# A change to a kernel

A Trainium2 kernel in raw Bass. Each change is traced through the code before it is run; then its result is given, and at the end why.

## The inputs

From the reference program:

~~~python
kernel_name = 'mk_prb_d1_jaxref_r8_6bd542'
~~~

The reference program's inputs, by name, type and shape:

~~~text
L0_attn_x: float32 [8, 512, 128]
L0_attn_delta: float32 [128, 2, 1]
L0_attn_alpha: float32 [128, 2, 1]
L0_attn_beta: float32 [128, 2, 1]
L0_attn_gamma: float32 [128, 2]
L0_attn_omega: float32 [128]
L0_ffn_Wg: float32 [4, 128, 4]
L0_ffn_bg: float32 [4, 4]
L0_ffn_W1: float32 [4, 128, 512]
L0_ffn_b1: float32 [4, 512]
L0_ffn_W2: float32 [4, 512, 128]
L0_ffn_b2: float32 [4, 128]
~~~

## The kernel

This version passes the check below. Parts that the changes do not touch are left out, as marked.

~~~python
from contextlib import ExitStack
from collections import namedtuple
import concourse.bass as bass
from concourse import mybir
F32 = mybir.dt.float32
F32R = mybir.dt.float32r
BF16 = mybir.dt.bfloat16
I32 = mybir.dt.int32
ALU = mybir.AluOpType
ACT = mybir.ActivationFunctionType
AX_X = mybir.AxisListType.X
P = 128
E = 4
R = 4
FC = 4
BLK = 512
HALF = 256
TILES = 4
GROUPS = 2
NB = 4
NT = NB * TILES
GT = NB * BLK
# ... lines 23 to 29 left out
TR = 4
RW = 133
ID_COL = 128
GATE_COL = 129
LN_EPS = 1e-05
# ... lines 35 to 51 stand in the diff
    for p, (g, r) in enumerate(PHASES):
        first.append(len(jobs))
        if p == 0:
            jobs += [Job(p, g, "D", i, i // E, i % E, BLK, i) for i in range(NB * E)]
        else:
            for turn, name in enumerate(LAST_JOBS if p == LAST else SORTED_JOBS):
                full, i = name[0] == "F", int(name[1])
                jobs.append(Job(p, g, name[0], i, i // 2 if full else None, None, BLK if full else HALF, turn))
    return jobs, first
JOBS, FIRST = job_list()
DENSE = FIRST[1]
NJ = len(JOBS)
STEPS = FC * NJ
# ... lines 65 to 90 stand in the diff
ACT_LATER = 4
DVE_LATER = 3
# ... lines 93 to 99 stand in the diff
S_TURN = {("N", 0): 0} | {name: n + 1 for n, name in enumerate(S_AT)}
L_AT = {name: place + 2 for name, place in S_AT.items() if name[0] in "NP"}
# ... lines 102 to 110 stand in the diff
        if gate.key[:-1] == name[:-1] and gate.key[-1] <= name[-1] < gate.key[-1] + gate.nb:
            return n
# ... lines 113 to 121 stand in the diff
for _p in SORT_GATE:
    MISC += [(RANK_AT[_p], 1, "ranks", _p), (RANK_AT[_p] + 3, 0, "places", _p), (ORDER_AT[_p], 1, "order", _p),
             (ORDER_AT[_p] + 3, 0, "pick", _p), (JOBS_AT[_p], 1, "jobs", _p), (JOBS_AT[_p] + 3, 0, "table", _p)]
# ... lines 125 to 136 stand in the diff
FIRST_NUMBER = 9
IN_TURN = (0, 1, 6, 7, 2, 3, 4, 5)
TABLE_STEPS = 7
def ema_and_routed_ffn_kernel(nc, x, delta, alpha, beta, gamma, omega, Wg, bg, W1, b1, W2, b2, out):
    B, T, H = x.shape
    F = W1.shape[2]
    N = delta.shape[1]
    EMA_SCALE = (1.0 / N) ** 0.5
    ROWS = E * FC + E + 1
    assert (B, T, H, F, N) == (GROUPS * NB, BLK, P, FC * P, 2)
# ... lines 147 to 149 left out
    with ExitStack() as ctx:
        def sb(name, shape, dt=F32):
            return ctx.enter_context(nc.sbuf_tensor(name, shape, dt))
        def ps(name, shape):
            return ctx.enter_context(nc.psum_tensor(name, shape, F32))
        def sem(name):
            return ctx.enter_context(nc.semaphore(name))
        x_tok = sb("x_tok", [P, B * TILES, H])
        xn_T = sb("xn_T", [P, B * T])
        state = [sb(f"state{g}", [P, GT]) for g in range(GROUPS)]
        cur_hi = [sb(f"cur_hi{g}", [P, GT], F32R) for g in range(GROUPS)]
        cur_lo = [sb(f"cur_lo{g}", [P, GT], F32R) for g in range(GROUPS)]
# ... lines 162 to 179 left out
        weighted = sb("weighted", [P, TR, BLK])
# ... lines 181 to 205 left out
        ident_i = [sb(f"ident_i{g}", [P, NT], I32) for g in range(GROUPS)]
# ... lines 207 to 220 left out
        bn = sb("bn", [P, B * TILES, 6])
        mv = sb("mv", [P, B * TILES, 2])
        var_eps = sb("var_eps", [P, B * TILES])
        half_bits = sb("half_bits", [P, B * TILES], I32)
        newton = sb("newton", [P, B * TILES])
        rstd = sb("rstd", [P, B * TILES])
        ema_in = sb("ema_in", [P, 4, N])
        ema_e = sb("ema_e", [P, 2, N])
        ema_s = sb("ema_s", [P, 2, N])
        ema_pa = sb("ema_pa", [P, N])
# ... lines 231 to 242 stand in the diff
        spare = ps("spare", [P, BLK])
        misc = ps("misc", [P, BLK])
        logit_ps = [misc[:, g * NT * 2 * E:(g + 1) * NT * 2 * E].rearrange("p (t s e) -> p t s e", s=2, e=E)
                    for g in range(GROUPS)]
        rank_ps = misc[:, 256:256 + CLASSES * NT]
# ... lines 248 to 251 left out
        omega_col = cols[:, E * FC + E:ROWS]
# ... lines 253 to 261 left out
        job_b_in = [sem(f"job_b_in{n}") for n in range(WR)]
        gate_bc_in = [sem(f"gate_bc_in{n}") for n in range(GR)]
        gate_rows_out = sem("gate_rows_out")
        zero_gate_out = sem("zero_gate_out")
# ... lines 266 to 272 stand in the diff
        consts = sem("consts")
        table_consts = sem("table_consts")
        row_consts = sem("row_consts")
        stats = sem("stats")
# ... lines 277 to 286 left out
        ema_chain = sem("ema_chain")
        q_ready = sem("q_ready")
# ... lines 289 to 297 left out
        spare_full = sem("spare_full")
        spare_free = sem("spare_free")
# ... lines 300 to 320 left out
        ema_step = sem("ema_step")
        pre_tanh_done = sem("pre_tanh_done")
        def wait(eng, s, value):
            if value > 0:
                eng.wait_ge(s, value)
        def block_cols(b):
            return slice(b * BLK, (b + 1) * BLK)
        def tiles_of(b, nb=1):
            return slice(b * TILES, (b + nb) * TILES)
# ... lines 330 to 351 left out
        def _(sp):
# ... lines 353 to 355 left out
            sp.dma_start(x_tok[:, 0:TILES, :], x_v[:, 0]).then_inc(x_in[0], 16)
            load_w2(0)
            sp.dma_start(x_tok[:, tiles_of(1), :], x_v[:, 1]).then_inc(x_in[1], 16)
            for e in range(1, E):
                sp.dma_start(w1_raw[:, e], W1[e]).then_inc(w1_in[e], 16)
                load_w2(e)
            sp.wait_ge(side_in, 48)
# ... lines 363 to 370 left out
            def job_weights(j):
                job = JOBS[j]
                n = (j - DENSE) % WR
                if j == FIRST[job.p]:
                    sp.wait_ge(table_ready, 3 * job.p)
                k = job.i if job.kind == "F" else 8 + job.i
                e = from_table(job.p, k, E - 1)
                if j == DENSE:
                    sp.wait_ge(w_lo, 2 * E)
                    sp.wait_ge(b_ready, 2)
                if j >= DENSE + WR:
                    sp.wait_ge(z_full, FC * (j - WR + 1))
# ... lines 383 to 385 left out
                if j >= DENSE + WR:
                    sp.wait_ge(y_full, j - WR + 1)
                sp.dma_start(w_job[:, n, 2 * F:4 * F].bitcast(F32),
                             w_all[:, bass.ds(e, 1), 2 * F:4 * F].rearrange("p o f -> p (o f)").bitcast(F32)
                             ).then_inc(job_w2_in[n], 16)
                if j >= DENSE + WR:
                    sp.wait_ge(combined, j - WR + 1)
                sp.dma_start(b_job[:, n, :], b_all[:, bass.ds(e, 1), :].rearrange("p o f -> p (o f)")
                             ).then_inc(job_b_in[n], 16)
            def gates_out(name):
                n = G_EVENTS.index(name)
                b0, nb = (name[2], 1) if name[1] == 0 else (0, NB)
                sp.wait_ge(spare_free, T_TURN[name] + 1)
                for b in range(b0, b0 + nb):
                    k = (b - b0) * TILES
                    sp.dma_start(gate_rows[PHASES[name[1]][0]][b * E * BLK:(b + 1) * E * BLK]
                                 .rearrange("(e t p) -> t e p", e=E, p=P),
                                 gate_T[k:k + TILES, :].rearrange("t (e p) -> t e p", e=E)).then_inc(gate_rows_out, 16)
                sp.wait_ge(gate_rows_out, 16 * gate_stores(n))
            def broadcast_gate(j):
                job = JOBS[j]
                wait(sp, combined, j - GR + 1)
                if job.kind == "D":
                    start = (job.b * E + job.e) * BLK
                elif job.kind == "F":
                    start = from_table(job.p, 23 + job.i, ZERO_GATE - BLK)
                else:
                    start = from_table(job.p, 18 + job.i, ZERO_GATE)
# ... lines 414 to 425 stand in the diff
                    job_weights(j)
                if j > 0:
                    job = JOBS[j - 1]
                    if job.kind == "D" and job.e == 0:
                        gates_out(("G", 0, job.b))
                    if job.kind == "F" and job.i == 0:
# ... lines 432 to 438 stand in the diff
            pool.memset(ident[:], 0.0).then_inc(consts, 1)
            pool.wait_ge(consts, 1)
            pool.affine_select(out=ident[:], in_=ident[:], compare_op=ALU.not_equal, fill=1.0, base=0,
                               pattern=[[-1, P]], channel_multiplier=1).then_inc(consts, 1)
            pool.dma_start(wg_raw[:], Wg.rearrange("r h e -> h r e")).then_inc(gate_in, 16)
            pool.dma_start(bg_bc[:].rearrange("p r e -> p (r e)"),
                           bg.rearrange("r e -> (r e)").partition_broadcast(P)).then_inc(gate_in, 16)
            pool.dma_start(ema_in[:, 2, :], beta.rearrange("d n o -> d (n o)")).then_inc(ema_out_in, 16)
            pool.dma_start(ema_in[:, 3, :], gamma).then_inc(ema_out_in, 16)
            pool.memset(lower[:], 0.0).then_inc(consts, 1)
# ... lines 449 to 455 stand in the diff
                lo = w_all[:, e, 2 * F * second + F:2 * F * (second + 1)]
                if hi_here:
                    pool.wait_ge(raw_in[e], 16)
                    pool.tensor_copy(hi, raw[:, e]).then_inc(w_hi, 1)
# ... lines 460 to 464 left out
            def row_parts():
                pool.wait_ge(w_lo, 2 * E)
                for g in range(GROUPS):
                    pool.iota(ident_i[g][:], pattern=[[P, NT]], base=g * GT, channel_multiplier=1
# ... lines 469 to 471 left out
                    pool.tensor_copy(rows[g][:, :, ID_COL:ID_COL + 1].rearrange("p t o -> p (t o)"),
                                     ident_i[g][:]).then_inc(row_consts, 1)
            def sort_consts():
# ... lines 475 to 486 left out
                pool.tensor_scalar(number_f[:], ident[0:BHE, 0:BHE], float(FIRST_NUMBER), 1.0, ALU.mult,
                                   ALU.add).then_inc(table_consts, 1)
                pool.wait_ge(table_consts, 8)
                pool.tensor_tensor(number_m[:], number_f[:], before_f[0:BHE, 0:BHE], ALU.add).then_inc(table_consts, 1)
# ... lines 491 to 495 left out
            def job_consts():
# ... lines 497 to 509 left out
                count_up(unit[:, :, :, :, 2], [[8, NB], [1, 2], [2, E]], -ZERO_GATE // HALF)
                count_up(job_part("number"), [[0, BHE], [1, EXTRAS]], FIRST_NUMBER)
                pool.memset(job_part("coef"), 0.0).then_inc(table_consts, 1)
                count_up(gate_row[:].rearrange("o (b i) -> o b i", i=2), [[E * BLK, NB], [0, 2]], 0)
# ... lines 514 to 518 left out
                for c, pair in enumerate(PAIRS):
                    for i, e in enumerate(pair):
# ... lines 521 to 524 left out
                pool.wait_ge(table_consts, 47)
                pool.tensor_copy(every_4th[:], number_f[:, 0:2 * NB]).then_inc(table_consts, 1)
                pool.dma_start(job_c_dram.rearrange("(o p) w -> o p w", o=1), job_c_row).then_inc(job_c_out, 16)
            def job_units():
                pool.wait_ge(job_c_out, 16)
# ... lines 530 to 542 stand in the diff
                    n = b * TILES + t
                    ins = pool.tensor_scalar(rows[b // NB][:, n % NT, 0:H], x_tok[:, n, :], mv[:, n, 0:1],
                                             rstd[:, n:n + 1], ALU.subtract, ALU.mult)
                ins.then_inc(xn_ready, 1)
            def state_copy(b):
                pool.wait_ge(spare_free, T_TURN["N", b] + 1)
                pool.tensor_copy(state[0][:, block_cols(b)], xn_T[:, block_cols(b)]).then_inc(state_copied, 1)
            def split_lo(name):
                g, b = where(name)
                src = xn_T[:, name[1] * BLK:(name[1] + 1) * BLK] if name[0] == "N" else state[g][:, block_cols(b)]
                pool.wait_ge(cur_hi_ready, S_TURN[name] + 1)
                pool.tensor_tensor(cur_lo[g][:, block_cols(b)], src, cur_hi[g][:, block_cols(b)].bitcast(F32),
                                   ALU.subtract).then_inc(cur_ready, 1)
            half_at = pool.alloc_register("half_at")
            def add(j):
                job = JOBS[j]
                if job.kind == "X":
# ... lines 560 to 562 left out
                    cols_at = bass.ds(pool.snap(half_at, min_val=0, max_val=GT - HALF), HALF)
# ... lines 564 to 566 left out
                wait(pool, added, j)
                if job.kind == "D":
                    pool.wait_ge(state_copied, job.b + 1)
                pool.tensor_tensor(state[job.g][:, cols_at], state[job.g][:, cols_at], weighted[:, j % TR, 0:job.n],
                                   ALU.add).then_inc(added, 1)
            def scatter(p, t):
                g = PHASES[p][0]
                if t == 0:
                    pool.wait_ge(position_ready, p)
                    pool.wait_ge(gate_ready, SORT_GATE[p] + 1)
# ... lines 577 to 579 left out
                    else:
                        pool.wait_ge(spare_free, T_TURN["P", p - 2, NB - 1] + 1)
                pool.indirect_dma_start(sorted_rows[g], bass.IndirectOffsetOnAxis(ap=position_i[g][:, t:t + 1], axis=0),
                                        rows[g][:, t, :], None).then_inc(scattered, 16)
            def load_sorted(p):
                g = PHASES[p][0]
                pool.wait_ge(scattered, 16 * NT * p)
                for b in range(NB):
                    pool.dma_start(rows[g][:, tiles_of(b), :],
                                   sorted_rows[g][b * BLK:(b + 1) * BLK].rearrange("(t p) w -> p t w", p=P)
                                   ).then_inc(row_in[b], 16)
            def gather(p, t):
                g = PHASES[p][0]
                if t == 0:
# ... lines 594 to 600 stand in the diff
                for t in range(b * TILES, (b + 1) * TILES):
                    pool.indirect_dma_start(out_rows[0:(g + 1) * GT], bass.IndirectOffsetOnAxis(ap=ident_i[g][:, t:t + 1], axis=0),
                                            x_tok[:, g * NT + t, :], None).then_inc(out_done, 16)
            state_copy(0)
            row_parts()
            for b in (4, 5, 6, 7):
                ln_apply(b)
            for s in range(STEPS):
# ... lines 609 to 616 stand in the diff
                    sort_consts()
                if s == 9:
                    ln_apply(3)
                if s == 15:
                    job_consts()
                if s == 24:
                    job_units()
                for name, when in S_AT.items():
                    if when == s:
                        if name[0] == "N" and name[1] < NB:
                            state_copy(name[1])
# ... lines 628 to 640 stand in the diff
                            finish(p, b)
            add(NJ - 1)
            for b in range(NB):
                if T_AT["P", LAST, b] + DVE_LATER + 1 >= STEPS:
                    finish(LAST, b)
            pool.wait_ge(out_done, 16 * B * TILES)
        @block.scalar
        def _(act):
            act.dma_start(w1_raw[:, 0], W1[0]).then_inc(w1_in[0], 16)
            for n, v in enumerate((delta, alpha)):
                act.dma_start(ema_in[:, n, :], v.rearrange("d n o -> d (n o)")).then_inc(ema_coef_in, 16)
            act.dma_start(side[0:E * FC, :], b1.rearrange("e (c p) -> (e c) p", p=P)).then_inc(side_in, 16)
            act.dma_start(side[E * FC:E * FC + E, :], b2).then_inc(side_in, 16)
            act.dma_start(side[E * FC + E:ROWS, :], omega.rearrange("(o p) -> o p", o=1)).then_inc(side_in, 16)
# ... lines 655 to 659 left out
            def from_spare(name):
                act.wait_ge(spare_full, T_TURN[name] + 1)
                if name == ("N", 0):
                    act.wait_ge(cur_ready, 1)
                g, b = where(name)
                if name[0] == "N":
                    dst = xn_T[:, name[1] * BLK:(name[1] + 1) * BLK]
                    src = spare[:]
                elif name[0] == "I":
                    if name == ("I", 1, 0):
                        act.wait_ge(job_c_out, 16)
                    dst, src = state[g][:, block_cols(b)], spare[:]
                elif name[0] == "G":
                    n = G_EVENTS.index(name)
                    wait(act, gate_rows_out, 16 * gate_stores(n - 1))
                    nt = TILES if name[1] == 0 else NT
                    dst, src = gate_T[0:nt, :], spare[0:nt, :]
                else:
                    dst = rows[g][:, tiles_of(b), 0:H]
                    src = spare[:].rearrange("p (t h) -> p t h", h=H)
                nc.scalar.copy(dst, src).then_inc(spare_free, 1)
# ... lines 681 to 683 left out
            act.wait_ge(consts, 2)
# ... lines 685 to 688 left out
            from_spare(("N", 0))
            act.wait_ge(cols_ready, 1)
            nc.scalar.copy(b_all[:, :, 0:FC], cols[:, 0:E * FC].rearrange("p (e c) -> p e c", c=FC)).then_inc(b_ready, 1)
            nc.scalar.copy(b_all[:, :, FC:FC + 1].rearrange("p e o -> p (e o)"),
                           cols[:, E * FC:E * FC + E]).then_inc(b_ready, 1)
            act.wait_ge(b_ready, 2)
            def gate_tanh_of(n):
                gate = GATES[n]
                act.wait_ge(gate_arg_done, n + 1)
# ... lines 698 to 704 stand in the diff
                    job = JOBS[j]
                    zs = z[:, s % ZR, 0:job.n]
                    if c == 0 and job.kind != "D":
                        act.wait_ge(job_b_in[slot(job)], 16 * uses(j))
                    bias = b_all[:, job.e, c:c + 1] if job.kind == "D" else b_job[:, slot(job), c:c + 1]
# ... lines 710 to 712 left out
                        act.wait_ge(gelu_done, s + 1)
                        nc.scalar.copy(h_hi[:, s % ZR, 0:job.n], zs).then_inc(hi_act, 1)
                    if s == 0:
                        gate_tanh_of(0)
                    for name, when in T_AT.items():
# ... lines 718 to 728 stand in the diff
                n0 = b * TILES
                for t in range(n0, n0 + TILES):
                    ins = dve.bn_stats(bn[:, t, :], x_tok[:, t, :])
                ins.then_inc(stats, 1)
                dve.wait_ge(stats, 2 * IN_TURN[b] + 1)
                for t in range(n0, n0 + TILES):
                    ins = dve.bn_aggr(mv[:, t, :], bn[:, t, :])
                ins.then_inc(stats, 1)
            def ln_rsqrt(k, b0, nb):
                here = tiles_of(b0, nb)
                n0 = RSQRT_STEPS * k
                dve.wait_ge(stats, 2 * (IN_TURN[b0] + nb))
                dve.tensor_scalar(var_eps[:, here], mv[:, here, 1], LN_EPS, None, ALU.add).then_inc(rstd_step, 1)
# ... lines 742 to 745 left out
                dve.tensor_scalar(rstd[:, here].bitcast(I32), half_bits[:, here], -1.0, float(RSQRT_MAGIC),
                                  ALU.mult, ALU.add).then_inc(rstd_step, 1)
                for i in range(NEWTON):
                    n = n0 + 3 + 3 * i
                    dve.wait_ge(rstd_step, n)
                    dve.scalar_tensor_tensor(out=newton[:, here], in0=rstd[:, here], scalar=-0.5, in1=rstd[:, here],
                                             op0=ALU.mult, op1=ALU.mult).then_inc(rstd_step, 1)
                    dve.wait_ge(rstd_step, n + 1)
                    dve.tensor_tensor(newton[:, here], newton[:, here], var_eps[:, here],
                                      ALU.mult).then_inc(rstd_step, 1)
                    dve.wait_ge(rstd_step, n + 2)
                    dve.scalar_tensor_tensor(out=rstd[:, here], in0=newton[:, here], scalar=1.5, in1=rstd[:, here],
                                             op0=ALU.add, op1=ALU.mult).then_inc(rstd_step, 1)
# ... lines 759 to 773 left out
            dve.wait_ge(spare_full, 1)
            dve.tensor_copy(cur_hi[0][:, 0:BLK], spare[:]).then_inc(cur_hi_ready, 1)
# ... lines 776 to 782 left out
            dve.wait_ge(consts, 4)
            def ema_coefficients():
                dve.wait_ge(ema_exp, 1)
                dve.wait_ge(ema_out_in, 32)
                dve.tensor_scalar(ema_s[:], ema_e[:], 1.0, None, ALU.add).then_inc(ema_chain, 1)
                dve.wait_ge(ema_chain, 1)
                dve.reciprocal(ema_e[:], ema_s[:]).then_inc(ema_chain, 1)
                dve.wait_ge(ema_chain, 2)
                dve.tensor_tensor(ema_pa[:], ema_e[:, 0, :], ema_e[:, 1, :], ALU.mult).then_inc(ema_chain, 1)
                dve.wait_ge(ema_chain, 3)
                dve.tensor_scalar(ema_q[:], ema_pa[:], -1.0, 1.0, ALU.mult, ALU.add).then_inc(q_ready, 1)
                dve.tensor_tensor(ema_c[:, 0, :], ema_e[:, 0, :], ema_in[:, 2, :], ALU.mult).then_inc(ema_chain, 1)
                dve.tensor_scalar(ema_c[:, 1, :], ema_in[:, 3, :], EMA_SCALE, 0.5, ALU.mult,
                                  ALU.mult).then_inc(ema_chain, 1)
                dve.wait_ge(ema_chain, 5)
                dve.tensor_tensor(ema_c[:, 2, :], ema_c[:, 0, :], ema_c[:, 1, :], ALU.mult).then_inc(ema_chain, 1)
                dve.wait_ge(cols_ready, 1)
                dve.tensor_scalar(omega_half[:], omega_col, 0.5, None, ALU.mult).then_inc(ema_chain, 1)
            def misc_written(kind, key):
                for other, done in (("logits", logits_full), ("ranks", rank_full), ("order", order_full), ("jobs", jobs_full)):
                    wait(dve, done, misc_before(kind, key, other))
            def gates(n, part):
# ... lines 805 to 810 left out
                if part == 0:
                    misc_written("gates", n)
                    bias = bg_bc[:, r:r + 1, :].broadcast_to([P, nt, E])
                    dve.tensor_tensor(lg[:, here, :], logit_ps[g][:, here, 0, :], bias, ALU.add).then_inc(gate_step, 1)
                    dve.wait_ge(gate_step, g0 + 1)
                    dve.tensor_tensor(lg[:, here, :], logit_ps[g][:, here, 1, :], lg[:, here, :],
                                      ALU.add).then_inc(logits_taken, 1)
                if part == 1:
# ... lines 819 to 823 left out
                    dve.tensor_tensor(ties[:, here], ties[:, here], lower[:].unsqueeze(1).broadcast_to([P, nt, E, E]),
                                      ALU.mult).then_inc(gate_step, 1)
                if part == 2:
                    dve.wait_ge(gate_step, g0 + 5)
                    dve.tensor_tensor(beats[:, here], beats[:, here], ties[:, here], ALU.add).then_inc(gate_step, 1)
                    dve.wait_ge(gate_step, g0 + 6)
                    dve.tensor_reduce(rank[:, here, :], beats[:, here], AX_X, ALU.add).then_inc(gate_step, 1)
# ... lines 831 to 834 left out
                    dve.tensor_scalar(half_sel[:, here, :], rank[:, here, :], 2.0, 0.5, ALU.is_lt,
                                      ALU.mult).then_inc(gate_step, 1)
                if part == 3:
                    dve.wait_ge(gate_step, g0 + 9)
                    dve.tensor_tensor(below_sel[:, here, :], below[:, here, :], half_sel[:, here, :],
                                      ALU.mult).then_inc(gate_step, 1)
                    dve.wait_ge(gate_step, g0 + 10)
                    dve.tensor_reduce(gap[:, here], below_sel[:, here, :], AX_X, ALU.add).then_inc(gap_done, 1)
# ... lines 843 to 846 left out
            def gate_weights(n):
# ... lines 848 to 852 left out
                dve.scalar_tensor_tensor(out=rows[g][:, here, GATE_COL:GATE_COL + E], in0=gate_tanh[:, here, :],
                                         scalar=1.0, in1=half_sel[:, here, :], op0=ALU.add,
                                         op1=ALU.mult).then_inc(gate_ready, 1)
            def classes(n):
# ... lines 857 to 860 left out
                dve.scalar_tensor_tensor(out=member[:, 0:3, here], in0=chosen(0, 1).broadcast_to([P, 3, nt]), scalar=4.0,
                                         in1=chosen(1, 4), op0=ALU.mult, op1=ALU.mult).then_inc(class_step, 1)
                dve.scalar_tensor_tensor(out=member[:, 3:5, here], in0=chosen(3, 4).broadcast_to([P, 2, nt]), scalar=4.0,
                                         in1=chosen(1, 3), op0=ALU.mult, op1=ALU.mult).then_inc(class_step, 1)
                dve.scalar_tensor_tensor(out=member[:, 5:6, here], in0=chosen(1, 2), scalar=4.0,
                                         in1=chosen(2, 3), op0=ALU.mult, op1=ALU.mult).then_inc(class_step, 1)
            def count_members(p):
# ... lines 868 to 870 left out
                dve.tensor_tensor_scan(so_far[:].rearrange("p c t -> p (c t)"), restart[:].rearrange("p c t -> p (c t)"),
                                       member[:].rearrange("p c t -> p (c t)"), 0.0, ALU.mult,
                                       ALU.add).then_inc(member_ready, 1)
            def positions(p, part):
                n0 = 4 * (p - 1)
                if part == 0:
                    misc_written("places", p)
                    dve.tensor_tensor_scan(ends[:], six[:], total_ps, 0.0, ALU.mult, ALU.add).then_inc(rank_step, 1)
# ... lines 879 to 881 left out
                    dve.tensor_tensor(place[:], rank_ps.rearrange("p (c t) -> p c t", c=CLASSES),
                                      starts[:].unsqueeze(2).broadcast_to([P, CLASSES, NT]),
                                      ALU.add).then_inc(rank_taken, 1)
                if part == 1:
                    dve.wait_ge(rank_taken, p)
                    dve.tensor_tensor(place[:], place[:], member[:], ALU.mult).then_inc(rank_step, 1)
                    dve.wait_ge(rank_step, n0 + 3)
                    dve.tensor_reduce(position[:], place[:].rearrange("p c t -> p t c"), AX_X,
                                      ALU.add).then_inc(rank_step, 1)
                    dve.wait_ge(rank_step, n0 + 4)
                    dve.tensor_copy(position_i[PHASES[p][0]][:], position[:]).then_inc(position_ready, 1)
            def job_part(name):
                return job_c[:, JC[name][0]:JC[name][1]].rearrange("p (k c) -> p k c", c=CLASSES)
            def table(p, part):
                n0 = TABLE_STEPS * (p - 1)
                if part == 0:
# ... lines 898 to 904 left out
                    dve.tensor_tensor(in_a[:], in_a[:], in_b[:], ALU.mult).then_inc(table_step, 1)
                    dve.wait_ge(table_step, n0 + 3)
                    dve.tensor_tensor(in_a[:], in_a[:], job_part("coef"), ALU.mult).then_inc(table_step, 1)
                if part == 1:
                    dve.wait_ge(table_step, n0 + 4)
                    wait(dve, jobs_full, p - 1)
# ... lines 911 to 913 left out
                if part == 2:
                    misc_written("pick", p)
                    dve.tensor_tensor(pick[:], job_c[:, JC["number"][0]:JC["number"][1]],
                                      order_ps.broadcast_to([BHE, EXTRAS]), ALU.is_equal).then_inc(picked, 1)
                if part == 3:
# ... lines 919 to 921 left out
                    dve.tensor_scalar(here[:, 13:18], jobs_ps[:, 13:18], float(HALF), None, ALU.mult).then_inc(table_ready, 1)
                    dve.tensor_scalar(here[:, 18:23], jobs_ps[:, 18:23], float(HALF), float(ZERO_GATE), ALU.mult,
                                      ALU.add).then_inc(table_ready, 1)
                    dve.scalar_tensor_tensor(out=here[:, 23:31], in0=jobs_ps[:, 0:8], scalar=float(BLK), in1=gate_row[:],
                                             op0=ALU.mult, op1=ALU.add).then_inc(table_ready, 1)
            def idents(p):
                g = PHASES[p][0]
                for b in range(NB):
                    dve.wait_ge(row_in[b], 16 * p)
                dve.tensor_copy(ident_i[g][:], rows[g][:, :, ID_COL:ID_COL + 1].rearrange("p t o -> p (t o)")
                                ).then_inc(ident_ready, 1)
            def split_hi(name):
                g, b = where(name)
                src = xn_T[:, name[1] * BLK:(name[1] + 1) * BLK] if name[0] == "N" else state[g][:, block_cols(b)]
                if name[0] == "P":
                    dve.wait_ge(added, block_done(name[1], b))
                else:
                    dve.wait_ge(spare_free, T_TURN[name] + 1)
                dve.tensor_copy(cur_hi[g][:, block_cols(b)], src).then_inc(cur_hi_ready, 1)
            def combine(j):
                job = JOBS[j]
                b2_col = b_all[:, job.e, FC:FC + 1] if job.kind == "D" else b_job[:, slot(job), FC:FC + 1]
                if j == 0:
                    dve.wait_ge(b_ready, 2)
                if job.kind != "D":
                    dve.wait_ge(job_b_in[slot(job)], 16 * uses(j))
                dve.wait_ge(y_full, j + 1)
                dve.wait_ge(gate_bc_in[j % GR], 16 * (j // GR + 1))
                wait(dve, added, j + 1 - TR)
# ... lines 951 to 989 stand in the diff
                gates(0, part)
            for s in range(STEPS):
                j, c = divmod(s, FC)
                job = JOBS[j]
# ... lines 994 to 1022 left out
                    ln_rsqrt(3, 2, 2)
                for name, when in S_AT.items():
                    if when == s:
                        split_hi(name)
                for n, gate in enumerate(GATES):
# ... lines 1028 to 1034 stand in the diff
                for p in SORT_GATE:
# ... lines 1036 to 1058 stand in the diff
                    add_rows(LAST, b)
        @block.tensor
        def _(pe):
            pe.wait_ge(consts, 2)
            def warm_up(count):
                for _ in range(count):
                    pe.transpose(z[:, ZR - 1, 0:P], ident[:], ident[:])
            def to_spare(name):
                turn = T_TURN[name]
                wait(pe, spare_free, turn)
                if name == ("N", 1):
                    pe.wait_ge(cur_ready, 1)
                if name[0] == "N":
# ... lines 1072 to 1076 left out
                    src = [rows[g][:, b * TILES + t, 0:H] for t in range(TILES)]
                elif name[0] == "P":
                    g, b = where(name)
                    pe.wait_ge(added, block_done(name[1], b))
                    src = [state[g][:, b * BLK + t * P:b * BLK + (t + 1) * P] for t in range(TILES)]
                elif name[0] == "I":
                    g, b = where(name)
                    pe.wait_ge(row_in[b], 16 * name[1])
                    src = [rows[g][:, b * TILES + t, 0:H] for t in range(TILES)]
                elif name[0] == "G":
                    g, b = where(name)
                    if name[1] == 0:
                        pe.wait_ge(gate_ready, (1, 2, 4, 5)[b])
                        here = tiles_of(b)
                    else:
                        for k in range(NB):
                            pe.wait_ge(row_in[k], 16 * name[1])
                        here = tiles_of(0, NB)
# ... lines 1095 to 1102 stand in the diff
            def misc_read(kind, key):
                for other, done, times in (("gates", logits_taken, 1), ("places", rank_taken, 1), ("pick", picked, 1),
                                           ("table", table_ready, 3)):
                    wait(pe, done, times * misc_before(kind, key, other))
            def logits(name):
# ... lines 1108 to 1114 left out
                w = wg_split[:, GATES[n].r, :, :].rearrange("p s e -> p (s e)")
                for t in range(TILES):
                    here = slice(b * BLK + t * P, b * BLK + (t + 1) * P)
                    dst = logit_ps[g][:, b * TILES + t].rearrange("p s e -> p (s e)")
# ... lines 1119 to 1121 left out
            def ranks(p):
# ... lines 1123 to 1126 left out
                pe.matmul(total_ps, ones_m[:], so_far[:, :, NT - 1:NT].rearrange("p c o -> p (c o)"), start=True,
# ... lines 1128 to 1148 left out
            def up(s):
                j, c = divmod(s, FC)
                job = JOBS[j]
                if c == 0:
                    if job.kind == "D" and job.e == 0:
                        pe.wait_ge(cur_ready, S_TURN["N", job.b] + 1)
                    if job.kind == "F":
                        pe.wait_ge(cur_ready, S_TURN["I", job.p, job.b] + 1)
                    if job.kind == "X":
                        pe.wait_ge(cur_ready, S_TURN["I", job.p, NB - 1] + 1)
# ... lines 1159 to 1168 left out
            def down(s):
                j, c = divmod(s, FC)
                job = JOBS[j]
                if c == 0:
# ... lines 1173 to 1176 left out
                    wait(pe, combined, j + 1 - YR)
# ... lines 1178 to 1217 left out
def kernel(**inputs):
# ... lines 1219 to 1224 left out
    for name in _INS:
        a = _np.ascontiguousarray(inputs[name])
        arrays[f"in_{name}_dram"] = a
        args.append(nc.dram_tensor(f"in_{name}_dram", a.shape, _mybir.dt.from_np(a.dtype), kind="ExternalInput").ap())
    for i, (shape, dtype) in enumerate(_OUTS):
        dt = _mybir.dt.from_np(_np.dtype(dtype))
        args.append(nc.dram_tensor(f"out_{i}_dram", shape, dt, kind="ExternalOutput").ap())
# ... lines 1232 to 1235 left out
~~~

## The check

Each version is built for the chip and then run in the instruction-level simulator with its race detector on. The run must end, and the outputs must be finite and agree with the reference within bounds. A version can fail by a data race, a semaphore race, a deadlock, NaN or inf, wrong values, a read of memory that it has not written, or a refusal by the build. The simulator fills memory that was never written with NaN and refuses most reads of bytes that still belong to an earlier tile.

## Change 1, to the kernel above

~~~diff
--- before.py
+++ after.py
@@ -35,17 +35,16 @@
 RSQRT_MAGIC = 0x5F3759DF
 NEWTON = 3
 RSQRT_STEPS = 3 + 3 * NEWTON
-EMA_STEPS = 7
+EMA_STEPS = 6
 GATE_STEPS = 10
 CLASS_STEPS = 3
-CH = 256
 ZERO_GATE = NB * E * BLK
 PHASES = [(0, 0), (1, 0), (0, 1), (1, 1), (0, 2), (1, 2), (0, 3), (1, 3)]
 LAST = len(PHASES) - 1
 FINAL_PHASES = (LAST - 1, LAST)
 PAIRS = [(0, 1), (0, 2), (0, 3), (1, 3), (2, 3), (1, 2)]
-SORTED_JOBS = "F0 F1 F2 X0 X1 F3 X2 X3 X4 F4 F5 F6 F7".split()
-LAST_JOBS = "F0 F1 X0 X1 X2 X3 X4 F2 F3 F4 F5 F6 F7".split()
+SORTED_JOBS = "F0 F1 F2 F3 X0 X1 F4 X2 X3 X4 F5 F6 F7".split()
+LAST_JOBS = "F0 F1 F2 F3 X0 X1 X2 X3 X4 F4 F5 F6 F7".split()
 Job = namedtuple("Job", "p g kind i b e n turn")
 def job_list():
     jobs, first = [], []
@@ -65,26 +64,33 @@
 def block_done(p, b):
     return 1 + max(j for j, job in enumerate(JOBS) if job.p == p and (job.kind == "X" or job.b == b))
 def hi_on_dve(s):
-    return False
+    return JOBS[s // FC].kind == "X" and s % FC == 3
 def ph(p, n):
     return FC * FIRST[p] + n if p <= LAST else STEPS + n
 T_AT = {("N", 0): -4, ("N", 1): 1, ("N", 4): 5, ("N", 5): 7, ("N", 6): 10, ("N", 7): 13, ("N", 2): 16, ("N", 3): 26,
-        ("G", 0, 0): 3, ("G", 0, 1): 15, ("G", 0, 2): 30, ("G", 0, 3): 42,
+        ("G", 0, 0): 3, ("G", 0, 1): 15, ("G", 0, 2): 33, ("G", 0, 3): 42,
         ("P", 0, 0): 18, ("P", 0, 1): 34, ("P", 0, 2): 50, ("P", 0, 3): ph(1, 2)}
 for _b in range(NB):
     T_AT["I", 1, _b] = (55, 57, 60, 62)[_b]
 T_AT["G", 1, 0] = 56
 for _p in range(1, LAST + 1):
     for _b in range(NB):
-        T_AT["P", _p, _b] = ph(_p, (38, 40, 46, 54)[_b])
+        T_AT["P", _p, _b] = ph(_p, (41, 43, 50, 54)[_b])
         if _p < LAST:
-            T_AT["I", _p + 1, _b] = ph(_p, (42, 45, 48, 50)[_b])
+            T_AT["I", _p + 1, _b] = ph(_p, (47, 52, 56, 59)[_b])
     if _p < LAST:
-        T_AT["G", _p + 1, 0] = ph(_p, 43)
+        T_AT["G", _p + 1, 0] = ph(_p, 48)
 for _b in range(NB):
-    T_AT["P", LAST, _b] = ph(LAST, (31, 38, 46, 52)[_b])
-for _c in range(16):
-    T_AT["A", _c] = ph(1 + _c // 3, (9, 30, 52)[_c % 3])
+    T_AT["P", LAST, _b] = ph(LAST, (38, 40, 46, 52)[_b])
+EMA_PHASE = (1, 2, 3, 4, 5, 6, 7, 7)
+EMA_AT = {b: [ph(EMA_PHASE[b], n) for n in (24, 25, 27, 30, 34, 37)] for b in range(GROUPS * NB)}
+EMA_TANH_AT = {b: ph(EMA_PHASE[b], 37) for b in EMA_AT}
+for _b in EMA_AT:
+    T_AT["A", _b] = ph(EMA_PHASE[_b], 37)
+EMA_AT[6] = [ph(LAST, n) for n in (0, 1, 2, 3, 4, 7)]
+EMA_AT[7] = [ph(LAST, n) for n in (8, 9, 10, 11, 13, 17)]
+EMA_TANH_AT |= {6: ph(LAST, 7), 7: ph(LAST, 17)}
+T_AT |= {("A", 6): ph(LAST, 8), ("A", 7): ph(LAST, 17)}
 T_AT = dict(sorted(T_AT.items(), key=lambda kv: kv[1]))
 T_TURN = {name: n for n, name in enumerate(T_AT)}
 G_EVENTS = [name for name in T_AT if name[0] == "G"]
@@ -93,7 +99,7 @@
 S_AT = {}
 for _name, _at in T_AT.items():
     if _name[0] in "NI" and _name != ("N", 0):
-        S_AT[_name] = _at + 5
+        S_AT[_name] = _at + 4
     elif _name[0] == "P" and _name[1] not in FINAL_PHASES:
         S_AT[_name] = _at + 2
 S_AT = dict(sorted(S_AT.items(), key=lambda kv: kv[1]))
@@ -102,9 +108,9 @@
 L_AT = dict(sorted(L_AT.items(), key=lambda kv: kv[1]))
 Gate = namedtuple("Gate", "key g r b0 nb start")
 GATES = [Gate(("N", 0), 0, 0, 0, 1, None), Gate(("N", 1), 0, 0, 1, 1, 11), Gate(("N", 4), 1, 0, 0, 4, 23),
-         Gate(("N", 2), 0, 0, 2, 1, 27), Gate(("N", 3), 0, 0, 3, 1, 36)]
+         Gate(("N", 2), 0, 0, 2, 1, 29), Gate(("N", 3), 0, 0, 3, 1, 36)]
 for _p in range(LAST - 1):
-    GATES.append(Gate(("P", _p, 0), PHASES[_p][0], PHASES[_p][1] + 1, 0, 4, ph(_p + 1, 9)))
+    GATES.append(Gate(("P", _p, 0), PHASES[_p][0], PHASES[_p][1] + 1, 0, 4, ph(_p + 1, 7)))
 G_TURN = {gate.key: n for n, gate in enumerate(GATES)}
 def gate_of(name):
     for n, gate in enumerate(GATES):
@@ -113,9 +119,9 @@
     raise KeyError(name)
 SORT_GATE = {p: G_TURN["N", 4] if p == 1 else G_TURN["P", p - 2, 0] for p in range(1, LAST + 1)}
 GROUP_GATES = list(SORT_GATE.values())
-RANK_AT = {p: GATES[SORT_GATE[p]].start + 6 for p in SORT_GATE}
-ORDER_AT = {p: ph(p - 1, 36) for p in SORT_GATE}
-JOBS_AT = {p: ph(p - 1, 39) for p in SORT_GATE}
+RANK_AT = {p: GATES[SORT_GATE[p]].start + 4 for p in SORT_GATE}
+ORDER_AT = {p: ph(p - 1, 40 if p == 1 else 20) for p in SORT_GATE}
+JOBS_AT = {p: ORDER_AT[p] + 3 for p in SORT_GATE}
 MISC = [(-4, 1, "logits", ("N", 0)), (-3, 0, "gates", 0)]
 MISC += [(place, 1, "logits", name) for name, place in L_AT.items()]
 MISC += [(gate.start, 0, "gates", n) for n, gate in enumerate(GATES) if n > 0]
@@ -125,12 +131,10 @@
 MISC = [(kind, key) for _, _, kind, key in sorted(MISC, key=lambda entry: entry[:2])]
 def misc_before(kind, key, other):
     return sum(k == other for k, _ in MISC[:MISC.index((kind, key))])
-EMA_AT = [(0, 2, 5, 6, 7, 9), (20, 21, 22, 23, 26, 29), (44, 45, 46, 47, 49, 51)]
-EMA_TANH_AT = (9, 28, 51)
-SCATTER_AT = {p: RANK_AT[p] + 5 for p in SORT_GATE}
-SCATTERS_A_STEP = 2
-LOAD_AT = {p: SCATTER_AT[p] + 9 for p in SORT_GATE}
-GATHER_AT = {LAST - 1: ph(LAST - 1, 0), LAST: ph(LAST, 4)}
+SCATTER_AT = {p: [ph(p - 1, n) for n in (14, 15, 17, 19, 21, 23, 24, 25, 27, 29, 31, 33, 35, 37, 39, 41)] for p in SORT_GATE}
+SCATTER_AT[1] = [31 + n + n // 3 for n in range(NT)]
+LOAD_AT = {p: SCATTER_AT[p][-1] + 1 for p in SORT_GATE}
+GATHER_AT = {LAST - 1: [ph(LAST - 1, 1 + n // 2) for n in range(NT)], LAST: [ph(LAST, 24 + n) for n in range(NT)]}
 JC = {"hi": (0, 18), "lo": (18, 36), "coef": (36, 54), "unit": (54, 57), "number": (57, 62)}
 JCW = 62
 BHE = NB * 2 * E
@@ -231,12 +235,11 @@
         ema_q = sb("ema_q", [P, N])
         ema_c = sb("ema_c", [P, 3, N])
         omega_half = sb("omega_half", [P, 1])
-        q_tab = sb("q_tab", [P, N, 1 + CH])
-        zeros = sb("zeros", [P, 1 + CH])
-        ema = sb("ema", [P, N, 1 + CH])
-        pre = sb("pre", [P, CH])
-        pre_tanh = sb("pre_tanh", [P, CH])
-        attn = sb("attn", [P, 2, CH])
+        zeros = weighted[0:1, TR - 1, 0:HALF]
+        ema = sb("ema", [P, N, T])
+        pre = sb("pre", [P, T])
+        pre_tanh = sb("pre_tanh", [P, T])
+        attn = sb("attn", [P, T])
         warm = sb("warm", [P, 1])
         z = ps("z", [P, ZR, BLK])
         y = ps("y", [P, YR, BLK])
@@ -266,7 +269,7 @@
         scattered = sem("scattered")
         row_in = [sem(f"row_in{b}") for b in range(NB)]
         x_stored = [sem(f"x_stored{g}") for g in range(GROUPS)]
-        x_gathered = sem("x_gathered")
+        x_gathered = [sem(f"x_gathered{b}") for b in range(NB)]
         job_c_out = sem("job_c_out")
         job_c_in = sem("job_c_in")
         out_done = sem("out_done")
@@ -414,12 +417,12 @@
                 src = gate_rows[job.g][start:start + BLK] if job.kind == "D" else gate_rows[job.g][bass.ds(start, job.n)]
                 sp.dma_start(gate_bc[:, j % GR, 0:job.n], src.partition_broadcast(P)).then_inc(gate_bc_in[j % GR], 16)
             def store_x(b):
-                sp.wait_ge(spare_free, T_TURN["A", 2 * b + 1] + 1)
+                sp.wait_ge(spare_free, T_TURN["A", b] + 1)
                 sp.dma_start(out_v[b], x_tok[:, tiles_of(b), :]).then_inc(x_stored[b // NB], 16)
             sp.wait_ge(consts, 5)
             for g in range(GROUPS):
                 sp.dma_start(gate_rows[g][ZERO_GATE:ZERO_GATE + HALF].rearrange("(o f) -> o f", o=1),
-                             zeros[0:1, 0:HALF]).then_inc(zero_gate_out, 16)
+                             zeros).then_inc(zero_gate_out, 16)
             sp.wait_ge(zero_gate_out, 32)
             for j in range(NJ + 1):
                 if DENSE <= j < NJ:
@@ -432,7 +435,7 @@
                         gates_out(("G", job.p, 0))
                     broadcast_gate(j - 1)
                 for b in range(B):
-                    if j == T_AT["A", 2 * b + 1] // FC + 3:
+                    if j == T_AT["A", b] // FC + 3:
                         store_x(b)
         @block.gpsimd
         def _(pool):
@@ -449,7 +452,7 @@
             pool.wait_ge(consts, 3)
             pool.affine_select(out=lower[:], in_=lower[:], compare_op=ALU.is_ge, fill=1.0, base=0,
                                pattern=[[-1, E], [1, E]], channel_multiplier=0).then_inc(consts, 1)
-            pool.memset(zeros[:], 0.0).then_inc(consts, 1)
+            pool.memset(zeros, 0.0).then_inc(consts, 1)
             def split_weights(e, second, hi_here):
                 raw, raw_in = (w2_raw, w2_in) if second else (w1_raw, w1_in)
                 hi = w_all[:, e, 2 * F * second:2 * F * second + F]
@@ -530,13 +533,6 @@
                 pool.dma_start(job_c[:], job_c_dram).then_inc(job_c_in, 16)
                 pool.wait_ge(job_c_in, 16)
                 pool.tensor_copy(units[:], job_c[:, JC["unit"][0]:JC["unit"][1]]).then_inc(table_consts, 1)
-            def scan_multiplier():
-                pool.wait_ge(consts, 5)
-                pool.wait_ge(q_ready, 1)
-                for n in range(N):
-                    pool.tensor_scalar(q_tab[:, n, :], zeros[:], ema_q[:, n:n + 1], None, ALU.add).then_inc(consts, 1)
-                pool.wait_ge(consts, 5 + N)
-                pool.memset(q_tab[:, :, 0:1], 0.0).then_inc(q_ready, 1)
             def ln_apply(b):
                 pool.wait_ge(rstd_step, RSQRT_STEPS * (3 if b >= 4 else 4))
                 for t in range(TILES):
@@ -594,7 +590,7 @@
                     pool.wait_ge(ident_ready, p - FINAL_PHASES[0] + 1)
                     pool.wait_ge(x_stored[g], 16 * NB)
                 pool.indirect_dma_start(x_tok[:, g * NT + t, :], None, out_rows[0:(g + 1) * GT],
-                                        bass.IndirectOffsetOnAxis(ap=ident_i[g][:, t:t + 1], axis=0)).then_inc(x_gathered, 16)
+                                        bass.IndirectOffsetOnAxis(ap=ident_i[g][:, t:t + 1], axis=0)).then_inc(x_gathered[t // TILES], 16)
             def finish(p, b):
                 g = PHASES[p][0]
                 pool.wait_ge(spare_free, T_TURN["P", p, b] + 1)
@@ -609,8 +605,6 @@
                 j, c = divmod(s, FC)
                 if c == 2 and j > 0:
                     add(j - 1)
-                if s == 4:
-                    scan_multiplier()
                 if s == 5:
                     ln_apply(2)
                 if s == 6:
@@ -628,13 +622,13 @@
                         split_lo(name)
                 for p in SORT_GATE:
                     for t in range(NT):
-                        if SCATTER_AT[p] + t // SCATTERS_A_STEP == s:
+                        if SCATTER_AT[p][t] == s:
                             scatter(p, t)
                     if LOAD_AT[p] == s:
                         load_sorted(p)
                 for p in FINAL_PHASES:
                     for t in range(NT):
-                        if GATHER_AT[p] + t // SCATTERS_A_STEP == s:
+                        if GATHER_AT[p][t] == s:
                             gather(p, t)
                     for b in range(NB):
                         if T_AT["P", p, b] + DVE_LATER + 1 == s:
@@ -698,7 +692,7 @@
                 nc.scalar.activation(gate_tanh[:, tiles_of(gate.b0, gate.nb), :],
                                      gate_arg[:, tiles_of(gate.b0, gate.nb), :], ACT.Tanh).then_inc(tanh_done, 1)
             def attention_tanh(c):
-                act.wait_ge(ema_step, EMA_STEPS * (c + 1))
+                act.wait_ge(ema_step, EMA_STEPS * c + 5)
                 nc.scalar.activation(pre_tanh[:], pre[:], ACT.Tanh).then_inc(pre_tanh_done, 1)
             for s in range(STEPS):
                     j, c = divmod(s, FC)
@@ -718,11 +712,11 @@
                         if by_act(name) and name != ("N", 0) and when + ACT_LATER == s:
                             from_spare(name)
                     for n, gate in enumerate(GATES):
-                        if n > 0 and gate.start + 5 == s:
+                        if n > 0 and gate.start + 4 == s:
                             gate_tanh_of(n)
-                    for chunk in range(16):
-                        if ph(1 + chunk // 3, EMA_TANH_AT[chunk % 3]) == s:
-                            attention_tanh(chunk)
+                    for batch, when in EMA_TANH_AT.items():
+                        if when == s:
+                            attention_tanh(batch)
         @block.vector
         def _(dve):
             def ln_stats(b):
@@ -951,39 +945,38 @@
                 dve.scalar_tensor_tensor(out=weighted[:, j % TR, 0:job.n], in0=y[:, j % YR, 0:job.n], scalar=b2_col,
                                          in1=gate_bc[:, j % GR, 0:job.n], op0=ALU.add,
                                          op1=ALU.mult).then_inc(combined, 1)
-            dve.memset(ema[:, :, 0:1], 0.0).then_inc(ema_step, 1)
             def attention(c, part):
-                s0 = EMA_STEPS * c + 1
-                chunk = slice(c * CH, (c + 1) * CH)
-                half = slice(c % 2, c % 2 + CH)
+                s0 = EMA_STEPS * c
+                here = xn_T[:, c * BLK:(c + 1) * BLK]
                 if part in (0, 1):
-                    dve.wait_ge(q_ready, 2)
-                    dve.wait_ge(ema_step, s0)
-                    dve.tensor_tensor_scan(ema[:, part, 1:1 + CH], q_tab[:, part, half], xn_T[:, chunk],
-                                           ema[:, part, 0:1], ALU.mult, ALU.add).then_inc(ema_step, 1)
+                    if c == 0:
+                        dve.wait_ge(q_ready, 1)
+                    wait(dve, ema_step, s0)
+                    dve.tensor_tensor_scan(ema[:, part, :], ema_q[:, part:part + 1].broadcast_to([P, T]), here, 0.0,
+                                           ALU.mult, ALU.add).then_inc(ema_step, 1)
                 if part == 2:
-                    dve.tensor_scalar(pre[:], xn_T[:, chunk], omega_half[:], None, ALU.mult).then_inc(ema_step, 1)
-                    dve.wait_ge(ema_step, s0 + 2)
-                    dve.tensor_copy(ema[:, :, 0:1], ema[:, :, CH:CH + 1]).then_inc(ema_step, 1)
+                    if c == 0:
+                        dve.wait_ge(ema_chain, 7)
+                    dve.tensor_scalar(pre[:], here, omega_half[:], None, ALU.mult).then_inc(ema_step, 1)
                 if part in (3, 4):
                     n = part - 3
-                    dve.wait_ge(ema_step, s0 + 4 + n)
-                    dve.scalar_tensor_tensor(out=pre[:], in0=ema[:, n, 1:1 + CH], scalar=ema_c[:, 2, n:n + 1],
-                                             in1=pre[:], op0=ALU.mult, op1=ALU.add).then_inc(ema_step, 1)
+                    dve.wait_ge(ema_step, s0 + 3 + n)
+                    dve.scalar_tensor_tensor(out=pre[:], in0=ema[:, n, :], scalar=ema_c[:, 2, n:n + 1], in1=pre[:],
+                                             op0=ALU.mult, op1=ALU.add).then_inc(ema_step, 1)
                 if part == 5:
                     dve.wait_ge(pre_tanh_done, c + 1)
-                    if c >= 2:
-                        dve.wait_ge(spare_full, T_TURN["A", c - 2] + 1)
-                    dve.scalar_tensor_tensor(out=attn[:, c % 2, :], in0=pre_tanh[:], scalar=1.0, in1=pre[:],
+                    if c >= 1:
+                        dve.wait_ge(spare_full, T_TURN["A", c - 1] + 1)
+                    dve.scalar_tensor_tensor(out=attn[:], in0=pre_tanh[:], scalar=1.0, in1=pre[:],
                                              op0=ALU.add, op1=ALU.mult).then_inc(ema_step, 1)
             def add_attention(c):
                 dve.wait_ge(spare_full, T_TURN["A", c] + 1)
-                x_here = x_tok[:, 2 * c:2 * c + 2, :].rearrange("p t h -> p (t h)")
-                dve.tensor_tensor(x_here, spare[:, 0:CH], x_here, ALU.add).then_inc(spare_free, 1)
+                x_here = x_tok[:, tiles_of(c), :].rearrange("p t h -> p (t h)")
+                dve.tensor_tensor(x_here, spare[:], x_here, ALU.add).then_inc(spare_free, 1)
             def add_rows(p, b):
                 g = PHASES[p][0]
                 dve.wait_ge(spare_full, T_TURN["P", p, b] + 1)
-                dve.wait_ge(x_gathered, 16 * NT * (p - FINAL_PHASES[0] + 1))
+                dve.wait_ge(x_gathered[b], 16 * TILES * (p - FINAL_PHASES[0] + 1))
                 here = x_tok[:, g * NT + b * TILES:g * NT + (b + 1) * TILES, :].rearrange("p t h -> p (t h)")
                 dve.tensor_tensor(here, spare[:], here, ALU.add).then_inc(spare_free, 1)
             for part in range(4):
@@ -1028,7 +1021,7 @@
                     for part in range(4):
                         if n > 0 and gate.start + part == s:
                             gates(n, part)
-                    if n > 0 and gate.start + 5 == s:
+                    if n > 0 and gate.start + 4 == s:
                         gate_weights(n)
                         if n in GROUP_GATES:
                             classes(n)
@@ -1036,23 +1029,23 @@
                     if RANK_AT[p] == s:
                         count_members(p)
                     for part in range(2):
-                        if RANK_AT[p] + 3 + part == s:
+                        if RANK_AT[p] + 3 == s:
                             positions(p, part)
-                    for part, when in enumerate((ORDER_AT[p] - 1, ORDER_AT[p], ORDER_AT[p] + 3, JOBS_AT[p] + 3)):
+                    for part, when in enumerate((ORDER_AT[p] - 2, ORDER_AT[p], ORDER_AT[p] + 3, JOBS_AT[p] + 3)):
                         if when == s:
                             table(p, part)
                 for p in FINAL_PHASES:
-                    if GATHER_AT[p] - 1 == s:
+                    if GATHER_AT[p][0] - 1 == s:
                         idents(p)
                     for b in range(NB):
                         if T_AT["P", p, b] + DVE_LATER == s:
                             add_rows(p, b)
-                for chunk in range(16):
-                    for part in range(6):
-                        if ph(1 + chunk // 3, EMA_AT[chunk % 3][part]) == s:
-                            attention(chunk, part)
-                    if T_AT["A", chunk] + DVE_LATER == s:
-                        add_attention(chunk)
+                for batch, steps in EMA_AT.items():
+                    for part, when in enumerate(steps):
+                        if when == s:
+                            attention(batch, part)
+                    if T_AT["A", batch] + DVE_LATER == s:
+                        add_attention(batch)
             combine(NJ - 1)
             for b in range(NB):
                 if T_AT["P", LAST, b] + DVE_LATER >= STEPS:
@@ -1095,8 +1088,8 @@
                     src = [rows[g][:, here, GATE_COL + e:GATE_COL + e + 1].rearrange("p t o -> p (t o)") for e in range(E)]
                 else:
                     chunk = name[1]
-                    pe.wait_ge(ema_step, EMA_STEPS * (chunk + 1) + 1)
-                    src = [attn[:, chunk % 2, t * P:(t + 1) * P] for t in range(CH // P)]
+                    pe.wait_ge(ema_step, EMA_STEPS * (chunk + 1))
+                    src = [attn[:, t * P:(t + 1) * P] for t in range(TILES)]
                 for t, part in enumerate(src):
                     ins = pe.transpose(spare[0:part.shape[1], t * P:(t + 1) * P], part, ident[:])
                 ins.then_inc(spare_full, 1)
~~~

### Trace

1. Hunks in order.
   - Constants: `EMA_STEPS` 7→6, `CH` gone, new job orders.
   - `hi_on_dve` becomes true for X jobs at c = 3.
   - `T_AT`, `EMA_AT`, `EMA_TANH_AT`, `S_AT`, gate starts, `RANK_AT`, `ORDER_AT`, `JOBS_AT`, `SCATTER_AT`, `LOAD_AT` and `GATHER_AT` are retimed.
   - Buffers: `q_tab` is removed, `zeros` aliases `weighted[0:1, TR - 1, 0:HALF]`, and `ema`, `pre`, `pre_tanh`, `attn` take T = 512 columns.
   - `x_gathered` becomes four semaphores.
   - `store_x` goes per batch; `scan_multiplier` and the `ema` memset go.
   - Attention is rewritten per batch; gate tanh and weights move to start+4; both parts of `positions` run at RANK+3; table part 0 runs at ORDER-2.
   - PE's "A" transposes four tiles.

2. Alias `zeros`. Pool writes it as the fifth `consts` increment; SP waits `consts` 5, stores it twice and waits `zero_gate_out` 32. Can DVE overwrite slot 3 during the store? The first writer is `combine(3)`, which waits `gate_bc_in[j % GR]`. SP issues that broadcast inside the job loop, after the wait for 32. Full DMA counts mean the data has landed, as the Trainium skill's DMA page states, so `combine(3)` follows both reads.

3. Removed `scan_multiplier`. It raised `consts` to 7 and `q_ready` to 2. The printed waits on `consts` are 1, 2, 3, 4 and 5, all still reached by the five Pool increments. `q_ready` now has one increment and one waited value, 1. `ema_chain` counts ema_s 1, reciprocal 2, pa 3, c0 4, c1 5, c2 6, omega 7; `wait_ge(ema_chain, 7)` is therefore reachable and covers `ema_c` and `omega_half`.

4. `ema_step`, batch 0: parts 0 and 1 give 1 and 2, part 2 gives 3. Part 3 waits 3 and gives 4; part 4 waits 4 and gives 5. ACT waits 5; part 5 gives 6; PE waits 6. Batch 3: s0 = 18, part 3 waits 21, ACT waits 23, PE waits 24. Batch 7: s0 = 42, ACT waits 47, PE waits 48. The former memset increment left together with the `+ 1` terms. Batches do not interleave: 6 occupies LAST steps 0 to 7, and 7 occupies 8 to 17.

5. Buffer reuse in attention. `ema` and `pre` of batch c-1 are finished at count 6c, which parts 0 and 1 wait for. `pre_tanh` is rewritten only after count 6c+5. The single `attn` is guarded by `spare_full` of ("A", c-1). Part 5 reads `pre` after ACT's tanh, which itself followed part 4. No same-engine read relies on the queue alone here.

6. Scan values. The old table zeroed the multiplier at a batch start and carried `ema` between halves. The new scan covers a whole 512-column batch with initial 0.0 and a constant `ema_q` column of step 0. The recurrence is the same. `add_attention` adds 512 PSUM columns to four x tiles, one PSUM input, so the widths agree.

7. Spare turns around A. For batches 0 to 5 the tanh, part 5 and A all fall on step 37; the old first chunk had all three on step 9. DVE frees A at 40, before P at 41. In LAST, I(7,3) is at 7 and A 6 at 8, so PE needs ACT's copy of step 11 at place 8. The old pair I at 55 and G at 56 needed ACT step 59 at place 56, the same lead of three.

8. P at ph(p, 41). X4 is now turn 9, so `block_done` asks for job 9, and Pool runs `add(9)` at step 42. Can PE at place 41 wait on Pool step 42? Job 9's last down step is 39. The old tight case was place 38 for job 8, last step 35, with add at 38; this one is a step tighter. The PE loop that orders `up`, `down` and `to_spare` is left out. Old LAST had place 52 with a job ending at 51, although that place may lie past the loop. No printed line makes a cycle; this stays a risk.

9. Input readiness. I(p+1,0) at 47 is copied by ACT at 51 and split at 51, before step 52. I(·,1) splits at 56 for F2 at 60. I(·,3) splits at 63 for X0 at 68. F4 at 76 needs block 2, split at 60. N2 and P(0,0) both split at 20; the sorted dictionaries keep N2 first for `S_TURN`, and every loop iterates `S_AT` in that order.

10. `misc` turns. For p ≥ 2: last logits 6, gates 7, ranks 11, places 14, order 20, pick and jobs 23, table 26. For p = 1: gate 23, ranks 27, N2 gates 29, places 30, logits 32, N3 gates 36, P(0,1) logits 38, order 40. The logits tie at 22 keeps one order in MISC and `L_AT`. The waits are generated from that list, so PE writes and DVE reads of the bank alternate. Whether the earlier table write at 26 can meet readers of the previous phase's table depends on how `here` is sliced, in lines left out.

11. `x_gathered[b]`: four gathers of 16 per phase, waits 64 and 128. Can LAST gathers help meet the 64? They start at ph(LAST, 24); Pool has by then run `finish(6, b)` up to step 6, each waiting a `spare_free` that follows `add_rows(6, b)`. The increments are therefore separated.

12. Lost ordering: `finish(p, 0)` may now scatter while gathers of blocks 1 to 3 still read `out_rows`. The declared ranges overlap, but identities are distinct rows. The old LAST gathers likewise had no `out_done` wait against `finish(6, b)`, whose rows lie inside their declared range, and those scatters overlap one another in the same way. Distinct rows mean no shared bytes.

13. Last stores. A 7 at LAST step 17 gives SP job FIRST+4+3, inside the loop. Pool blocks at step 24 on `x_stored`, with jobs up to 4 of the phase added. `combine` may run TR jobs further, so SP's waits on `combined` can be met.

14. `hi_on_dve` enables a DVE path in left-out lines; its counts cannot be checked. SBUF: removed 2056 + 1028 bytes, added 2040 + 2048, a net growth of about 1 KiB per partition; the total cannot be formed.

15. No printed line yields a fault. The riskiest new access is the `zeros` alias, closed by `sp.wait_ge(zero_gate_out, 32)` before the broadcasts. The remaining doubt is a deadlock at place 41 and the hidden DVE path. A pass is forecast.

Verdict before the run: it passes the check (chance of passing: 73 in 100).

### Result

The version passed the check.

## Why change 1 passed

A near version deadlocked:

~~~text
DeadlockException: Deadlock detected!
simulate(): machine quiescent with 17 timeline(s) still parked — deadlock:
  Core 0: DVE waits for an instruction of its own.
  Core 0: DVE is stuck at I-8984 (TensorScalarPtr, kernel.py:955): ema_step (Sem193) is 41 and must be >= 42. DVE I-8984 (TensorScalarPtr, kernel.py:955) would add 1, but DVE is stuck at it; 6 more instructions would add to it.
  Core
~~~

From that version to this one:

~~~diff
--- before.py
+++ after.py
@@ -89,5 +89,5 @@
     T_AT["A", _b] = ph(EMA_PHASE[_b], 37)
 EMA_AT[6] = [ph(LAST, n) for n in (0, 1, 2, 3, 4, 7)]
-EMA_AT[7] = [ph(LAST, n) for n in (6, 8, 9, 11, 13, 17)]
+EMA_AT[7] = [ph(LAST, n) for n in (8, 9, 10, 11, 13, 17)]
 EMA_TANH_AT |= {6: ph(LAST, 7), 7: ph(LAST, 17)}
 T_AT |= {("A", 6): ph(LAST, 8), ("A", 7): ph(LAST, 17)}
@@ -120,5 +120,5 @@
 SORT_GATE = {p: G_TURN["N", 4] if p == 1 else G_TURN["P", p - 2, 0] for p in range(1, LAST + 1)}
 GROUP_GATES = list(SORT_GATE.values())
-RANK_AT = {p: GATES[SORT_GATE[p]].start + 3 for p in SORT_GATE}
+RANK_AT = {p: GATES[SORT_GATE[p]].start + 4 for p in SORT_GATE}
 ORDER_AT = {p: ph(p - 1, 40 if p == 1 else 20) for p in SORT_GATE}
 JOBS_AT = {p: ORDER_AT[p] + 3 for p in SORT_GATE}
@@ -713,5 +713,5 @@
                             from_spare(name)
                     for n, gate in enumerate(GATES):
-                        if n > 0 and gate.start + 5 == s:
+                        if n > 0 and gate.start + 4 == s:
                             gate_tanh_of(n)
                     for batch, when in EMA_TANH_AT.items():
@@ -1027,5 +1027,5 @@
                             classes(n)
                 for p in SORT_GATE:
-                    if RANK_AT[p] + 1 == s:
+                    if RANK_AT[p] == s:
                         count_members(p)
                     for part in range(2):
~~~

The deciding place is the handover from batch 6 to batch 7 on DVE in the last phase. `ema_step` is one running count of six per batch, and part 0 or 1 of batch 7 waits for `EMA_STEPS * c` = 42.

That 42nd increment is DVE's own: part 5 of batch 6, issued at step 7 by `EMA_AT[6] = [ph(LAST, n) for n in (0, 1, 2, 3, 4, 7)]`. The line `EMA_AT[7] = [ph(LAST, n) for n in (8, 9, 10, 11, 13, 17)]` puts the waiter after it.

The near version began batch 7 at step 6. Parts 0 to 4 of batch 6 had then brought the count to 36 + 5 = 41, and DVE stopped at a wait that only its later part 5 could meet. The message says this: 41, needed 42, "DVE waits for an instruction of its own". The stuck scan plus "6 more instructions" makes 7, which is 48 - 41: part 5 of batch 6 and parts 1 to 5 of batch 7.

Part 5's own wait can be met: tanh waits for 6 * 6 + 5 = 41, reached by part 4 at step 4. The deciding rule comes from the code and the message: an engine that issues in order cannot pass a wait whose only missing increment stands later in its own stream.

The trace in hindsight. The forecast was right. Step 4 decided it: "Batches do not interleave: 6 occupies LAST steps 0 to 7, and 7 occupies 8 to 17", with batch 7's base of 42. It did not say that an earlier start would make DVE wait on itself, and step 15 named the `zeros` alias as the riskiest access instead; that alias is closed by the line quoted there.



Steps 8, 10 and 14 left doubts on left-out lines: the PE loop order, the reach of `here` in the table, and the `hi_on_dve` counts. The simulator pass settles all three for this schedule in the simulator, and the build settles space. Nothing was run on a chip.

To carry over. When work sharing one running semaphore count is retimed on an engine, list that engine's own issue order and check that each wait's last missing increment comes before the wait, above all where one batch follows another.
